# A change to a kernel

A Trainium2 kernel in Tile. Each change is traced through the code before it is run; then its result is given, and at the end why.

## The inputs

From the reference program:

~~~python
kernel_name = 'mk_adj_preln_d4_adj_256_d86bb6'
~~~

The reference program's inputs, by name, type and shape:

~~~text
x: float32 [128, 64, 256]
adj: float32 [64, 64]
L0_gnn_W1: float32 [512, 256]
L0_gnn_b1: float32 [512]
L0_gnn_g1: float32 [512]
L0_gnn_be1: float32 [512]
L0_gnn_W2: float32 [256, 512]
L0_gnn_b2: float32 [256]
L0_gnn_g2: float32 [256]
L0_gnn_be2: float32 [256]
L1_gnn_Wg0: float32 [256, 256]
L1_gnn_bg0: float32 [256]
L1_gnn_Wg1: float32 [256, 256]
L1_gnn_bg1: float32 [256]
L1_gnn_Wih: float32 [4, 1024, 256]
L1_gnn_Whh: float32 [4, 1024, 256]
L1_gnn_bih: float32 [4, 1024]
L1_gnn_bhh: float32 [4, 1024]
L2_gnn_Wqkv: float32 [256, 768]
L2_gnn_Wo: float32 [256, 256]
L3_gnn_W: float32 [256, 768]
~~~

## The kernel

This version passes the check below. Parts that the changes do not touch are left out, as marked.

~~~python
from contextlib import ExitStack
import concourse.bass as bass
import concourse.tile as tile
from concourse import mybir
from concourse.masks import make_identity
from concourse._compat import with_exitstack
F32 = mybir.dt.float32
AF = mybir.ActivationFunctionType
OP = mybir.AluOpType
AX = mybir.AxisListType
P = 128
EPS = 1e-5
# ... lines 13 to 36 left out
):
    nc = tc.nc
    B, T, D = x.shape
    H0 = w1t.shape[1]
    KD = D // P
# ... lines 42 to 44 left out
    SKIP = wih_t.shape[0]
    HEADS = 4
    HD = D // HEADS
    CH = 512
    NJ = CH // P
    NB = CH // T
    NCH = B * T // CH
    SUP = 2
    Q = P // 32
    assert 2 * T == P and D == 2 * P and HD * 2 == P and NCH % SUP == 0
# ... lines 55 to 57 left out
    res = ctx.enter_context(tc.tile_pool(name="res", bufs=1))
    small = ctx.enter_context(tc.tile_pool(name="small", bufs=4))
    def pool(name, bufs, side="left"):
        stack = ExitStack()
        return stack.enter_context(tc.tile_pool(name=name, bufs=bufs, side=side,
                                                reuse_waits="tile")), stack.close
    psum = []
    def banks_of(stage, **tags):
        if psum:
            psum.pop()[2]()
        stack = ExitStack()
        psum.append((stack.enter_context(tc.tile_pool(name=stage, bufs=1, space=bass.MemoryType.PSUM,
                                                      reuse_waits="tile")), tags, stack.close))
    def bank(name, tag="ps"):
        return psum[0][0].tile([P, CH], F32, tag=tag, name=name, bufs=psum[0][1][tag])
# ... lines 73 to 77 left out
    def rsqrt(dst, src, eps):
        nc.gpsimd.tensor_scalar(dst, src, eps, None, op0=OP.add)
        nc.gpsimd.tensor_tensor(dst, dst, mhalf[:, : dst.shape[1]], OP.pow)
# ... lines 81 to 89 left out
    def degrees(setup, others):
# ... lines 91 to 96 left out
        rsqrt(dinv, deg, 1.0)
        return dinv
    def normalized(setup, an, dinv):
        rows = setup.tile([P, P], F32, name="rows")
        nc.vector.tensor_scalar(rows, an, dinv, None, op0=OP.mult)
        pt = bank("pt_ahat")
        nc.tensor.transpose(pt[:, :P], rows, ident)
        return pt
    def masks(setup):
        causal = setup.tile([P, P], F32, name="causal")
        nc.gpsimd.affine_select(
            out=causal, in_=adj_bd, pattern=[[-1, P]], compare_op=OP.is_ge, fill=NEG, base=0,
            channel_multiplier=1,
        )
        for e in range(2):
            r = slice(e * T, (e + 1) * T)
            nc.vector.tensor_copy(mask2[r, :], causal[r, r])
            for i in range(2):
                nc.vector.tensor_scalar(mask3[r, i * T : (i + 1) * T], adj_bd[r, r], 0.0, NEG,
                                        op0=OP.is_equal, op1=OP.mult)
    def keep_busy(n, name):
        ps = bank(f"idle_{name}")
        for i in range(n):
            nc.tensor.transpose(ps[:, :P], ident, ident)
    def ln_stats(src, name, tiles=range(NJ)):
        n = len(tiles)
        st = small.tile([P, n, 6], F32, tag=f"ln_st{n}", name=f"st_{name}")
        mv = small.tile([P, n, 2], F32, tag=f"ln_mv{n}", name=f"mv_{name}")
        for i, j in enumerate(tiles):
            nc.vector.bn_stats(st[:, i, :], src[:, j, :])
            nc.vector.bn_aggr(mv[:, i, :], st[:, i, :])
        rstd = small.tile([P, n], F32, tag=f"ln_rstd{n}", name=f"rstd_{name}")
        rsqrt(rstd, mv[:, :, 1], EPS)
        return mv, rstd
    def ln_moments(src, name, tiles):
        n = len(tiles)
        st = small.tile([P, n, 6], F32, tag=f"ln_st{n}", name=f"st_{name}")
        mv = small.tile([P, n, 2], F32, tag=f"ln_mv{n}", name=f"mv_{name}")
        for i, j in enumerate(tiles):
            nc.vector.bn_stats(st[:, i, :], src[:, j, :])
            nc.vector.bn_aggr(mv[:, i, :], st[:, i, :])
            yield
        rstd = small.tile([P, n], F32, tag=f"ln_rstd{n}", name=f"rstd_{name}")
        rsqrt(rstd, mv[:, :, 1], EPS)
        yield mv, rstd
    def ln_apply(dst, src, mv, rstd, name, tiles=range(NJ), by_pool=False):
        n = len(tiles)
        nmr = small.tile([P, n], F32, tag=f"ln_nmr{n}", name=f"nmr_{name}")
        if by_pool:
            nc.gpsimd.tensor_tensor(nmr, mv[:, :, 0], rstd, OP.mult)
            nc.gpsimd.tensor_scalar(nmr, nmr, -1.0, None, op0=OP.mult)
        else:
            nc.vector.scalar_tensor_tensor(nmr, mv[:, :, 0], -1.0, rstd, op0=OP.mult, op1=OP.mult)
# ... lines 150 to 159 stand in the diff
            if j % 2:
                yield
    def half(r):
        return slice(r * T, (r + 1) * T)
    def aggregate(src, mat, name):
        banks = [bank(f"agg{e}_{name}").rearrange("p (k j t) -> p k j t", j=NJ, t=T) for e in range(2)]
        for j in range(NJ):
            for k in range(KD):
                for i in range(2):
                    for e in range(2):
                        f = slice(k * P + i * T, k * P + (i + 1) * T)
                        nc.tensor.matmul(banks[e][half(i), k, j, :], src[half(e), j, f],
                                         mat[half(e), half(e)], start=True, stop=True)
        return [ps.rearrange("p k j t -> p (k j) t") for ps in banks]
    def to_channels(dst, src, name):
        for k in range(KD):
            ps = bank(f"tc{k}_{name}")
            pv = ps.rearrange("p (a r h n) -> p h r a n", a=Q, r=2, h=2)
            for j in range(NJ):
                nc.tensor.transpose(pv[:, j // 2, j % 2], src[:, j, k * P : (k + 1) * P], ident)
            if k % 2 == 0:
                nc.vector.tensor_copy(dst[:, k, :], ps)
            else:
                nc.scalar.copy(dst[:, k, :], ps)
    def to_tokens(src, name):
        banks = [bank(f"at{h}_{name}") for h in range(NJ // 2)]
        for j in range(NJ):
            for k in range(KD):
                f = j % 2 * D + k * P
                nc.tensor.transpose(banks[j // 2][:, f : f + P], src(k, j), ident)
        return banks
    dram = ctx.enter_context(tc.tile_pool(name="dram", bufs=4, space=bass.MemoryType.DRAM))
    def put(mid, name, tag="far", bufs=12):
        far = dram.tile([P, Q, CH * KD // Q], F32, tag=tag, name=f"far_{name}", bufs=bufs)
        nc.sync.dma_start(far, mid)
        return far
    def get(dst, far):
        src = far.rearrange("(a t) b n -> b t a n", a=Q)
        for b in range(Q):
            nc.sync.dma_start(dst[b * 32 : (b + 1) * 32], src[b])
    def reorder(dst, far, pairs):
        for i in range(2):
            for e in range(2):
                q = 2 * i + e if pairs else 2 * e + i
                v = far.rearrange("(x y n) (z r) d -> x y n z (r d)", x=2, y=2, r=2)
                v = v.rearrange("e h n t d -> e t n h d") if pairs else v.rearrange(
# ... lines 206 to 214 left out
    def add_squares(dst, base, src):
        for h in range(2):
# ... lines 217 to 219 left out
            nc.vector.tensor_add(part(dst), part(base), src[:, q].rearrange("p q (n c) -> p q n c", c=32))
    def bn_steps(stats, bn, pool, name, biased):
        n = stats.shape[1]
        mv = pool.tile([P, n, 2], F32, name=f"mv_{name}")
        sc = pool.tile([P, n], F32, name=f"sc_{name}")
        sh = pool.tile([P, n], F32, name=f"sh_{name}")
        for m in range(n):
            one = slice(m, m + 1)
            nc.vector.bn_aggr(mv[:, m, :], stats[:, m, :, :].rearrange("p c s -> p (c s)"))
            rsqrt(sc[:, one], mv[:, m, 1:2], EPS)
            yield
            if not biased:
                nc.vector.tensor_add(mv[:, m, 0:1], mv[:, m, 0:1], bn[:, 0, one])
            nc.vector.tensor_mul(sc[:, one], sc[:, one], bn[:, 1, one])
            nc.vector.tensor_mul(sh[:, one], mv[:, m, 0:1], sc[:, one])
            nc.vector.tensor_sub(sh[:, one], bn[:, 2, one], sh[:, one])
            if not biased:
                nc.vector.scalar_tensor_tensor(sh[:, one], bn[:, 0, one], sc[:, one], sh[:, one],
                                               op0=OP.mult, op1=OP.add)
            yield sc, sh
# ... lines 240 to 257 left out
    z1, z1whole, h1, hs, aggs = {}, {}, {}, {}, {}
# ... lines 259 to 266 left out
    def shift0(c, late):
        for mv, rstd in late:
            nmr = small.tile([P, NJ], F32, tag=f"ln_nmr{NJ}", name=f"nmr_a{c}")
            nc.gpsimd.tensor_tensor(nmr, mv[:, :, 0], rstd, OP.mult)
            nc.gpsimd.tensor_scalar(nmr, nmr, -1.0, None, op0=OP.mult)
            shifts[c] = rstd, nmr
    def apply0(c, *tiles):
        if c >= NCH:
            return
        if c not in hs:
            hs[c] = l0.tile([P, NJ, D], F32, tag="h", name=f"h_{c}")
        rstd, nmr = shifts[c]
        for j in tiles:
            nc.scalar.activation(hs[c][:, j, :], xts[c][:, j, :], AF.Relu, bias=nmr[:, j : j + 1],
                                 scale=rstd[:, j : j + 1])
    def aggregate0(c, by_both=True):
        aggs[c] = l0.tile([P, KD, CH], F32, tag="agg", name=f"agg_{c}")
        dst = aggs[c].rearrange("p k (j e t) -> p e (k j) t", e=2, t=T)
        for e, ps in enumerate(aggregate(hs.pop(c), ahat_t, f"a{c}")):
# ... lines 286 to 294 left out
    def stats1(c, *ms):
        for m in ms:
            nc.vector.bn_stats(st1[:, m, c, :], z1[c][m])
# ... lines 298 to 349 left out
    def stats2(c, m):
        nc.vector.bn_stats(st2[:, m, c, :], z2[c][:, m, :])
    def new_h1(c):
        h1[c] = l0b.tile([P, KH, CH], F32, tag="h1", name=f"h1_{c}")
    class Seven2:
# ... lines 355 to 387 left out
        def stats(self, m):
            nc.vector.bn_stats(st2[:, m, self.c, :], z2[self.c][:, m, :])
    with tc.manual_schedule(engines={mybir.EngineType.PE, mybir.EngineType.DVE,
# ... lines 391 to 402 left out
        for c in range(2):
            hs[c] = l0.tile([P, NJ, D], F32, tag="h", name=f"h_{c}")
        nc.sync.dma_start(bn1_sb, bn1)
        others = setup.tile([P, P], F32, name="others")
        nc.vector.tensor_scalar(others, ident, -1.0, 1.0, op0=OP.mult, op1=OP.add)
# ... lines 408 to 410 left out
        stats = [ln_stats(xts[0], "a00", parts[0])]
# ... lines 412 to 418 left out
        stats.append(next(late))
        ln_apply(hs[0], xts[0], *stats[0], "a00", parts[0])
        nc.vector.tensor_scalar(ahat_t, pt[:, :P], dinv, None, op0=OP.mult)
        ln_apply(hs[0], xts[0], *stats[1], "a01", parts[1])
        stats = [ln_stats(xts[1], "a10", parts[0])]
        aggregate0(0)
        stats.append(ln_stats(xts[1], "a11", parts[1]))
        for i in range(2):
            ln_apply(hs[1], xts[1], *stats[i], f"a1{i}", parts[i])
        keep_busy(8, "c")
        load0(2)
        third = ln_stats(xts[2], "a2")
        agg = aggs.pop(0)
        new_z1(0)
        for m in range(KH):
            if 2 * m == KH:
                aggregate0(1)
                hs[2] = l0.tile([P, NJ, D], F32, tag="h", name="h_2")
                ln_apply(hs[2], xts[2], *third, "a2")
# ... lines 438 to 456 left out
    with tc.manual_schedule(engines={mybir.EngineType.PE, mybir.EngineType.DVE,
# ... lines 458 to 462 left out
        for _ in range(NJ):
# ... lines 464 to 483 left out
        more = sums_of(w2_sums, w2_sb.rearrange("p (i k) (m f) -> p i m k f", i=2, m=KD))
        for c in range(2, NCH - 1):
# ... lines 486 to 517 left out
            if c > 6 and more:
                more.pop(0)()
# ... lines 520 to 554 left out
    with tc.manual_schedule(engines={mybir.EngineType.PE}):
# ... lines 556 to 602 left out
        def weight_sums(p, q):
            w = stage.tile([P, 16, P], F32, tag="ws", name=f"ws_{p}_{q}", bufs=2)
            for i, src in enumerate((wih_t, whh_t)):
                nc.sync.dma_start(
                    w[:, 8 * i : 8 * i + 4, :].rearrange("p (k c) f -> p k (c f)", k=KD),
                    src[p - 1].rearrange("(k p) f -> p k f", p=P)[:, :, q * D : (q + 1) * D])
# ... lines 609 to 614 left out
            for at, n, src in ((0, 1, 0), (1, 7, 2), (8, 6, 10)):
                nc.sync.dma_start(far[:, at : at + n], w[:, src : src + n])
# ... lines 617 to 620 left out
    with tc.manual_schedule(engines={mybir.EngineType.PE, mybir.EngineType.DVE,
# ... lines 622 to 624 left out
        for c in range(2, NCH - 1):
# ... lines 626 to 645 left out
            if z:
                z.stats(0)
# ... lines 648 to 662 left out
            if z:
                z.stats(1)
# ... lines 665 to 684 left out
        a.stats(0)
# ... lines 686 to 688 left out
        a.stats(1)
    tc.no_sync_barrier()
    with tc.manual_schedule(engines={mybir.EngineType.PE}):
        c = NCH - 1
        banks = product2([c], False)
        for m in range(KD):
            nc.vector.bn_stats(st2[:, m, c, :], banks[c, m])
# ... lines 696 to 702 left out
    xs = {}
    w1, close_w1 = pool("w1", 1)
    l1, close_l1 = pool("l1", 2)
    l1r, close_l1r = pool("l1r", 2, "right")
# ... lines 707 to 715 left out
    def load_single():
        rest = l1.tile([P, KD, CH], F32, tag="cell", name="wih1_rest", bufs=1)[:, 0, : 3 * P]
# ... lines 718 to 729 left out
    coming = [(p, q) for _ in range(NCH // SUP) for p in range(2, SKIP + 1) for q in GATES]
    wsets = {}
    def load_sets(n):
        for _ in range(min(n, len(coming))):
# ... lines 734 to 737 left out
    def scaled(y, c, m):
# ... lines 739 to 742 left out
        else:
            nc.vector.tensor_scalar(y[:, m, :], z2[c][:, m, :], sc2[:, one], sh2[:, one],
                                    op0=OP.mult, op1=OP.add)
    def conv_tile(c):
        t = l1.tile([P, KD * CH], F32, tag="cv", name=f"cv_{c}", bufs=2)
# ... lines 748 to 772 left out
    def to_hT(c, e, ps):
        hT = hTs[c // SUP].rearrange("p k (t i j e) -> p i e k j t", i=SUP, j=NJ, e=2)[:, c % SUP]
        for k in range(KD):
            nc.scalar.activation(hT[:, e, k], ps.rearrange("p (k j) t -> p k j t", k=KD)[:, k], AF.Relu)
    def first_convolutions(c):
        xt = early[:, c].rearrange("p k n -> p (k n)").rearrange("p (j d) -> p j d", d=D)
        nc.sync.dma_start(xt, xr[c])
        y, h = conv_tile(c)
        for m in range(KD):
            scaled(y, c, m)
        banks = to_tokens(lambda k, j: y[:, k, j * P : (j + 1) * P], f"b{c}")
        yield
        xs[c] = res.tile([P, NJ, D], F32, tag=f"r{c}", name=f"xs_{c}")
        parts, stats = [range(2 * i, 2 * i + 2) for i in range(2)], []
        for i, ps in enumerate(banks):
            t = slice(2 * i, 2 * i + 2)
            nc.vector.tensor_add(xs[c][:, t, :], xt[:, t, :], ps.rearrange("p (j d) -> p j d", d=D))
            stats.append(ln_stats(xs[c], f"b{c}{i}", parts[i]))
            if not i:
                yield
        for i, part in enumerate(parts):
            ln_apply(h, xs[c], *stats[i], f"b{c}{i}", part)
            yield
        for e, ps in enumerate(aggregate(h, adjt_bd, f"b{c}")):
            if e:
                nc.scalar.copy(by_batch(y)[:, e], ps)
            else:
                nc.vector.tensor_copy(by_batch(y)[:, e], ps)
        yield
        v = early[:, SUP + c]
        bounded(v, product_v(c, y))
        yield
        biased(h, product_u(c, v))
        yield
        for e, ps in enumerate(aggregate(h, adjt_bd, f"c{c}")):
            to_hT(c, e, ps)
        yield
    def convolutions(c):
        y, h = conv_tile(c)
        for m in range(KD):
            scaled(y, c, m)
        yield
        mid = res.tile([P, Q, CH * KD // Q], F32, tag=f"r{c}", name=f"ym_{c}")
        for k in range(KD):
            nc.vector.transpose(
                mid.rearrange("p b (j k c) -> p k j b c", j=NJ, k=KD)[:, k],
                y[:, k, :].rearrange("p (j b t) -> p j b t", b=Q, t=32))
        far = put(mid, f"y{c}")
        dst = y.rearrange("p k (q n) -> p (k q) n", q=2)
        get(dst, far)
        xs[c] = res.tile([P, NJ, D], F32, tag=f"r{c}", name=f"xs_{c}")
        nc.sync.dma_start(xs[c], xr[c])
# ... lines 825 to 832 stand in the diff
        for e, ps in enumerate(banks):
            nc.vector.tensor_copy(by_batch(y)[:, e], ps)
        yield
        banks = product_v(c, y)
        yield
        bounded(y, banks)
        yield
        banks = product_u(c, y)
        yield
        biased(h, banks)
        yield
        banks = aggregate(h, adjt_bd, f"c{c}")
        yield
        for e, ps in enumerate(banks):
            to_hT(c, e, ps)
            yield
    BLOCKS = {1: (0, 7), 2: (1, 8), 3: (6, 13), 4: (2, 9), 5: (3, 10), 6: (4, 11), 7: (5, 12)}
    def columns_x(p, hv):
        nw, nb = hv.shape[2] // p, hv.shape[3]
        odd = nw % 2
        inner = nb // 2 if odd else nb
        def tokens(k, s, j):
            v = hv[:, k, s : s + (nw - 1) * p + 1 : p, :]
            if odd:
                return v[:, :, j * inner : (j + 1) * inner]
            return v[:, j * nw // 2 : (j + 1) * nw // 2, :]
        return nw, nb, inner, tokens
    def operands_x(p, hv, name, s):
        nw, nb, inner, tokens = columns_x(p, hv)
        m = nw * nb // 2
        t = l1.tile([P, 2 * CH], F32, tag="xd", name=f"xd_{name}_{s}", bufs=3)
        t = [t[:, i * m : (i + 1) * m].rearrange("p (a b) -> p a b", b=inner) for i in range(4)]
        b = {(k, j): tokens(k, s, j) for k in range(KD) for j in range(2)}
        for f in differences(nc.gpsimd, t, b[0, 0], b[0, 1], b[1, 0], b[1, 1]):
            f()
        return {5: t[0], 6: t[1], 7: t[2], 4: t[3], 1: b[0, 0], 2: b[1, 0], 3: b[1, 1]}
    def lstm(p, hv, name, follows, ox, ending):
        nw, nb, inner, tokens = columns_x(p, hv)
        n = nb * nw
        m = n // 2
        bs = bias[:, p - 1, :]
        odd = nw % 2
        def cols(s):
            return slice(s, s + (nw - 1) * p + 1, p)
        def folded(t):
            return t.rearrange("p (a b) -> p a b", b=inner)
        def columns_of(t):
            return t.rearrange("p (j a b) -> p j a b", j=2, b=inner)
        def natural(t):
# ... lines 882 to 891 stand in the diff
            nc.scalar.activation(gate(q, c, part), src, AF.Tanh if q == 2 else AF.Sigmoid,
                                 bias=bs[:, q * KD + c : q * KD + c + 1])
        halves = [slice(0, m), slice(m, n)]
        every = slice(0, n)
        def new_state(s, c, part, engine=nc.vector):
            if s < p - 1:
                nc.vector.tensor_mul(hn[:, c, part], gate(3, c, part), gate(2, c, part))
            elif part == every:
                nc.vector.tensor_mul(natural(hv[:, c, cols(s), :]), columns_of(gate(3, c)),
                                     columns_of(gate(2, c)))
            else:
                j = halves.index(part)
                engine.tensor_tensor(tokens(c, s, j), folded(gate(3, c, part)),
                                     folded(gate(2, c, part)), OP.mult)
        b = {(k, j): hn[:, k, halves[j]] for k in range(KD) for j in range(2)}
        dh = differences(nc.vector, [hd[:, i, :m] for i in range(4)], b[0, 0], b[0, 1], b[1, 0], b[1, 1])
        oh = {i: folded(a) for i, a in {1: b[0, 0], 2: b[1, 0], 3: b[1, 1], 4: hd[:, 3, :m],
                                        5: hd[:, 0, :m], 6: hd[:, 1, :m], 7: hd[:, 2, :m]}.items()}
        class First:
            def __init__(self, q, tags):
                self.q, self.ps = q, [bank(f"{t}{q}_{name}_{i}", t) for i, t in enumerate(tags)]
            def psum(self, kind):
                return self.ps[kind in (5, 3)][:, m:n] if kind in (2, 3) else self.ps[kind in (5, 3)][:, :m]
            def product(self, kind):
                nc.tensor.matmul(folded(self.psum(kind)), wsets[p, self.q][:, BLOCKS[kind][0], :], ox[0][kind],
                                 start=kind in (1, 5), stop=True, skip_group_check=True)
            def copy(self, c, j, kind):
                nc.scalar.copy(gate(self.q, c, halves[j]), self.psum(kind))
            def add(self, dst, a, kind):
                nc.vector.tensor_add(gate(self.q, dst[0], halves[dst[1]]),
                                     gate(self.q, a[0], halves[a[1]]), self.psum(kind))
        firsts = [First(q, tags) for q, tags in ((0, "yz"), (2, "yz"), (3, "xx"))]
        def all_first(*fs):
            for f in fs:
                for u in firsts:
                    f(u)
        def made(kind):
            return lambda u: u.product(kind)
        all_first(made(1), lambda u: u.copy(0, 0, 1), made(5), lambda u: u.copy(1, 1, 5))
        yield
        all_first(made(2), lambda u: u.add((0, 0), (0, 0), 2), made(3), made(6), lambda u: u.add((0, 1), (1, 1), 6),
                  made(7), lambda u: u.add((1, 1), (1, 1), 7), lambda u: u.add((0, 1), (0, 1), 3), made(4),
# ... lines 934 to 941 stand in the diff
        nc.vector.tensor_mul(cells[:, 1, :n], gate(0, 1), gate(2, 1))
        nc.scalar.activation(gate(2, 1), cells[:, 1, :n], AF.Tanh)
        new_state(0, 1, every)
        dh[1]()
        dh[2]()
        class Unit:
            def __init__(self, q, s):
                self.q, self.s = q, s
                self.banks, self.of = {}, {1: "x", 6: "x", 7: "x", 4: "x", 5: "y", 2: "z", 3: "z"}
            def psum(self, kind):
                return self.banks[self.of[kind]][:, m:n] if kind == 3 else self.banks[self.of[kind]][:, :m]
            def product(self, kind, parts="xh"):
                tag = self.of[kind]
                for part in parts:
                    first = tag not in self.banks
                    if first:
                        self.banks[tag] = bank(f"{tag}{self.q}_{name}_{self.s}", tag)
                    i = "xh".index(part)
                    nc.tensor.matmul(folded(self.psum(kind)), wsets[p, self.q][:, BLOCKS[kind][i], :],
                                     (ox[self.s] if part == "x" else oh)[kind], start=first,
                                     stop=(part == "h"), skip_group_check=True)
            def copy(self, kind):
                nc.scalar.copy(gate(self.q, kind // 5, halves[kind // 5]), self.psum(kind))
            def add(self, dst, a, kind):
                nc.vector.tensor_add(gate(self.q, *dst), gate(self.q, *a), self.psum(kind))
            def c11(self):
                self.add((0, halves[0]), (0, halves[0]), 2)
            def v5(self):
                self.add((0, halves[1]), (1, halves[1]), 3)
            def u4(self):
                self.add((0, halves[1]), (1, halves[1]), 6)
            def c12(self):
                self.add((0, halves[1]), (0, halves[1]), 3)
            def u5(self):
                self.add((0, halves[1]), (0, halves[1]), 6)
            def c22(self):
                self.add((1, halves[1]), (1, halves[1]), 7)
            def act(self, part):
                if part == 0:
                    act(self.q, 0, every, gate(self.q, 0))
                elif part == 1:
                    act(self.q, 1, halves[1], gate(self.q, 1, halves[1]))
                else:
                    act(self.q, 1, halves[0], self.psum(4))
        def each(us, *fs):
            for f in fs:
# ... lines 988 to 996 left out
        for s in range(1, p):
            last = s == p - 1
            B = [Unit(q, s) for q in (1, 3)]
            if not last:
# ... lines 1001 to 1009 left out
            if last:
                load_sets(2)
            nc.gpsimd.tensor_mul(gates[:, 0, :, :n], gates[:, 0, :, :n], gates[:, 2, :, :n])
            each(B, pe(1), do("copy", 1))
            each(B[:1], pe(2), do("v5"), do("c11"))
            if not last:
# ... lines 1016 to 1018 left out
            if last:
                each(B[1:], pe(3))
            A = [] if last else [Unit(q, s + 1) for q in (0, 2)]
            each(A, pe(5, "x"))
            def cell(c, part):
                nc.vector.tensor_mul(cells[:, c, part], cells[:, c, part], gate(1, c, part))
                nc.vector.tensor_add(cells[:, c, part], cells[:, c, part], gate(0, c, part))
                nc.scalar.activation(gate(2, c, part), cells[:, c, part], AF.Tanh)
            each(B[:1], do("u5"), do("act", 0))
            if last:
# ... lines 1029 to 1031 left out
                cell(0, every)
            else:
                each(B[1:], do("u5"), do("act", 0))
                each(B, pe(7))
                cell(0, every)
# ... lines 1037 to 1040 left out
            if not last:
# ... lines 1042 to 1045 left out
            cell(1, halves[1])
            B[1].act(2)
            cell(1, halves[0])
            new_state(s, 1, halves[1])
            if not last:
                dh[1]()
            new_state(s, 1, halves[0], nc.gpsimd if follows and last else nc.vector)
            if last:
                load_sets(2)
                ending()
            else:
                dh[2]()
            yield
    def residual(c, hT):
        i = c % SUP
        mid = l1r.tile([P, Q, CH * KD // Q], F32, tag="g", name=f"hm_{c}", bufs=3)
        for k in range(KD):
            for e in range(2):
                nc.vector.transpose(
                    mid.rearrange("p (e h) (j k c) -> p k e j h c", e=2, j=NJ, k=KD)[:, k, e],
                    hT[:, k, :].rearrange("p (h t i j e) -> p i e j h t", h=Q // 2, i=SUP, j=NJ,
                                          e=2)[:, i, e])
        far = put(mid, f"h{c}")
        yield
        dst = hT[:, i, :].rearrange("p (q n) -> p q n", q=Q)
        get(dst, far)
        yield
        add_squares(xs[c], xs[c], dst)
        yield
    KINDS1 = {1: 0, 2: 1, 4: 2, 5: 3, 6: 4, 7: 5, 3: 6}
    def blocks(sc, hv):
        def tokens(k, j):
            if sc:
                return hv[:, k, j * T // 2 : (j + 1) * T // 2, :].rearrange("p t b -> p (t b)")
            return hv[:, k, :, j * NB : (j + 1) * NB]
        return {(k, j): tokens(k, j) for k in range(KD) for j in range(2)}
    def block_sums(b, name):
        t = []
        for i in range(2):
            part = l1.tile([P, 2 * CH], F32, tag="xd", name=f"xd_{name}_{i}", bufs=3)
            for v in (part[:, :CH], part[:, CH:]):
                wide = b[0, 0].shape[1:]
                t.append(v.rearrange("p (a b) -> p a b", b=wide[1]) if len(wide) > 1 else v)
        a = b[0, 0], b[0, 1], b[1, 0], b[1, 1]
        for f in differences(nc.vector, t, *a)[:1] + differences(nc.gpsimd, t, *a)[1:]:
            f()
        return t
# ... lines 1093 to 1101 stand in the diff
        def at(g, c, j):
            return (more if j else cells)[:, c, :m] if g == 2 else gates[:, 2 * g + j, c, :m]
        right = {1: b[0, 0], 2: b[1, 0], 3: b[1, 1]}
        ys, xs_ = [[bank(f"{n}_{name}_{g}", tag) for g, tag in enumerate(tags)]
                   for n, tags in (("y1", "yyz"), ("x1", "zxx"))]
        def ps(g, kind):
            return (ys if kind in (2, 5, 3) else xs_)[g][:, :m]
        def product(kind):
            for g in range(3):
                nc.tensor.matmul(folded(ps(g, kind)), wih1[:, g, KINDS1[kind], :], right[kind],
                                 start=kind in (2, 5, 1), stop=True, skip_group_check=True)
        def act(g, c, j, src=None):
            q = GATES[g]
            nc.scalar.activation(at(g, c, j), at(g, c, j) if src is None else src,
                                 AF.Tanh if q == 2 else AF.Sigmoid,
                                 bias=bs[:, q * KD + c : q * KD + c + 1])
        def cell(engine, c, j):
            engine.tensor_tensor(at(0, c, j), at(0, c, j), at(1, c, j), OP.mult)
        def tanh(c, j):
            nc.scalar.activation(at(0, c, j), at(0, c, j), AF.Tanh)
        def state(c, j):
            nc.vector.tensor_mul(b[c, j], folded(at(2, c, j)), folded(at(0, c, j)))
        def copy(dst, kind):
            for g in range(3):
                nc.scalar.copy(at(g, *dst), ps(g, kind))
        def add(dst, kind):
            for g in range(3):
                nc.vector.tensor_add(at(g, *dst), at(g, *dst), ps(g, kind))
        product(2)
        copy((0, 0), 2)
        begun = bool(t)
        if not begun:
            yield
            t = block_sums(b, name)
        right.update(zip((5, 6, 7, 4), t))
        product(1)
        add((0, 0), 1)
        for g in range(3):
            act(g, 0, 0)
        cell(nc.gpsimd, 0, 0)
        if begun:
            yield
        product(5)
        copy((1, 1), 5)
        tanh(0, 0)
        product(6)
        copy((0, 1), 6)
        state(0, 0)
        yield
        product(3)
        add((0, 1), 3)
        for g in range(3):
            act(g, 0, 1)
        cell(nc.gpsimd, 0, 1)
        product(7)
        add((1, 1), 7)
        act(0, 1, 1)
        tanh(0, 1)
        act(1, 1, 1)
        act(2, 1, 1)
        state(0, 1)
        cell(nc.vector, 1, 1)
        yield
        product(4)
        act(0, 1, 0, ps(0, 4))
        tanh(1, 1)
        act(1, 1, 0, ps(1, 4))
        act(2, 1, 0, ps(2, 4))
        cell(nc.vector, 1, 0)
        tanh(1, 0)
        state(1, 1)
        state(1, 0)
# ... lines 1174 to 1179 stand in the diff
        def ending(p):
            if p < SKIP:
                operands[p + 1] = {s: operands_x(p + 1, hv, names[p + 1], s) for s in range(2)}
            elif sc < NCH // SUP - 1:
                nxt = hTs[sc + 1].rearrange("p k (t b) -> p k t b", t=T)
                operands[1] = block_sums(blocks(sc + 1, nxt), f"{sc + 1}_1")
        yield from single(blocks(sc, hv), names[1], operands.pop(1, None), lambda: ending(1))
        for p in range(2, SKIP + 1):
            yield from lstm(p, hv, names[p], p == SKIP and sc < NCH // SUP - 1, operands.pop(p),
                            lambda: ending(p))
    def new_hT(sc):
        hTs[sc] = l1r.tile([P, KD, SUP * CH], F32, tag="hT", name=f"hT_{sc}")
    st, steps = {}, {}
    def step(f):
        steps[f.__name__] = f
    def norm(c, l):
        st[c, "n" + l] = ln_stats(xs[c], f"n{l}_{c}")
    def apply(c, l, h):
        st[c, "h" + l] = h
        ln_apply(h, xs[c], *st.pop((c, "n" + l)), f"n{l}_{c}")
    def transposes(c, l, hT):
        st[c, "hT" + l] = hT.rearrange("p k (a n) -> p k a n", n=P)
        to_channels(hT, st[c, "h" + l], f"n{l}_{c}")
    far2 = {}
    def to_pairs(c):
        far = put(xs[c], f"n{c}")
        yield
        reorder(xs[c], far, True)
# ... lines 1208 to 1215 stand in the diff
        channel_squares(mid, h)
        far2[c] = put(mid, f"n2{c}", tag=f"n2{c}", bufs=1)
        yield
    def load2(c, hT):
# ... lines 1220 to 1232 stand in the diff
                                     mybir.EngineType.SP}):
        new_hT(0)
        early = l1.tile([P, 4, KD, CH], F32, tag="gates", name="early", bufs=1)
        convs = {c: (convolutions if c >= SUP else first_convolutions)(c) for c in range(NCH)}
        aheads = {c: ahead(c) for c in range(NCH - SUP)}
        for n, i in enumerate(START):
            if n == 5:
                nc.vector.tensor_add(c2, c2_ps[:, :D], bg1_sb)
                nc.vector.tensor_add(bias, bias, bias2)
            for at, fill, name in ((6, 16, "d"), (9, 6, "e"), (10, 6, "f")):
                if n == at:
                    keep_busy(fill, name)
            next(convs[i])
            if n == 1:
                singles = load_single()
                next(singles)
                load_sets(6)
            if n == 9:
                next(singles)
    banks_of("psum1", x=2, y=2, z=2, ps=2)
    tc.no_sync_barrier()
# ... lines 1254 to 1259 stand in the diff
                for n in places:
                    todo.setdefault(n, []).append(unit)
            if sc < last:
                for i in range(SUP):
                    units((CONV if sc else FIRST)[i], convs[(sc + 1) * SUP + i])
                new_hT(sc + 1)
            if sc:
                for i in range(SUP):
                    units(RESIDUAL[i], residual((sc - 1) * SUP + i, hTs[sc - 1]))
            else:
# ... lines 1270 to 1276 stand in the diff
            if sc + 1 < last:
                for i in range(SUP):
                    units(BEGUN[i], convs[(sc + 2) * SUP + i])
            n = -1
            for mark in lstms(sc, hTs[sc]):
                n = n + 0.5 if mark else int(n) + 1
                for u in todo.pop(n, ()):
                    next(u)
                if sc == last and n in IDLE:
                    keep_busy(IDLE[n], f"l{n}")
                if sc == last and n == 8:
                    new_hT(sc + 1)
                    for c in range(SUP):
                        load2(c, hTs[sc + 1][:, c, :].rearrange("p (q n) -> p q n", q=Q))
            assert not todo
    close_l1()
    close_w1()
    banks_of("psum2", ps=8)
    w2p, close_w2 = pool("w2", 1)
    l2, close_l2 = pool("l2", 2)
    wqv_sb = w2p.tile([P, KD, 2 * D], F32, name="wqv_sb")
    nc.sync.dma_start(wqv_sb, products_far)
    wqk_sb, wvo_sb = wqv_sb[:, :, :D], wqv_sb[:, :, D:]
    w3_sb = w2p.tile([P, KD, 3 * D], F32, name="w3_sb")
    nc.sync.dma_start(w3_sb, w3.rearrange("(k p) f -> p k f", p=P))
    def project_v(dst, hT, w, first, name, pairs=range(NJ // 2)):
        for t in pairs:
            ps = bank(f"v_{name}_{t}").rearrange("p (j d) -> p j d", d=D)
            for i in range(2):
                j = 2 * t + i
                for k in range(KD):
                    nc.tensor.matmul(ps[:, i, :], hT[:, k, j, :], w[:, k, first : first + D], start=(k == 0),
                                     stop=(k == KD - 1))
            nc.scalar.copy(dst[:, 2 * t : 2 * t + 2, :], ps)
    def project_t(m, hT, w, name):
        ps = bank(f"p{m}_{name}")
        for k in range(KD):
            nc.tensor.matmul(ps.rearrange("p (a n) -> p a n", n=P), w[:, k, m * P : (m + 1) * P],
                             hT[:, k], start=(k == 0), stop=(k == KD - 1))
        return ps
    def shifted(s, n, name):
        mx = small.tile([P, n], F32, tag=f"mx{n}", name=f"mx_{name}")
        nc.vector.tensor_reduce(mx, s, AX.X, OP.max)
        nc.gpsimd.tensor_tensor(s, s, mx[:, :, None].to_broadcast([P, n, T]), OP.subtract)
    def sums(s, n, name):
        sm = small.tile([P, n], F32, tag=f"sm{n}", name=f"sm_{name}")
        nc.vector.tensor_reduce(sm, s, AX.X, OP.add)
        return sm
    def divided(s, sm, n, name):
        rs = small.tile([P, n], F32, tag=f"rs{n}", name=f"rs_{name}")
        nc.vector.reciprocal(rs, sm)
        nc.vector.tensor_mul(s, s, rs[:, :, None].to_broadcast([P, n, T]))
    def transposed(dst, src, n, name):
        for b in range(0, n, NJ):
            w = min(n - b, NJ)
            ps = bank(f"tr_{name}_{b}")
            for i in range(w):
                nc.tensor.transpose(
                    ps[:, i * P : (i + 1) * P],
                    src[:, 2 * (b + i) : 2 * (b + i) + 2, :].rearrange("p r t -> p (r t)"), ident)
# ... lines 1337 to 1369 left out
    def score2(c):
# ... lines 1371 to 1378 left out
        nc.vector.scalar_tensor_tensor(s, ps, float(D) ** -0.5,
                                       mask2[:, None, :].to_broadcast([P, NJ, T]),
                                       op0=OP.mult, op1=OP.add)
# ... lines 1382 to 1394 left out
    def out2(c):
# ... lines 1396 to 1403 left out
        for r in range(2):
            nc.vector.tensor_add(pairs(xs[c], r), pairs(xs[c], r), ps[r])
    @step
    def keep(c):
        st[c, "far"] = put(xs[c], f"x{c}")
# ... lines 1409 to 1499 left out
    def norm3a(c):
        t = [small.tile([P, NJ, i], F32, tag=f"ln_{i}_4", name=f"st{i}_n3_{c}") for i in (6, 2)]
        st[c, "stats"] = t
        stats_of(c, range(2))
    def stats_of(c, tiles):
        stats, mv = st[c, "stats"]
        for j in tiles:
            nc.vector.bn_stats(stats[:, j, :], xs[c][:, j, :])
            nc.vector.bn_aggr(mv[:, j, :], stats[:, j, :])
    @step
    def norm3b(c):
        stats_of(c, range(2, NJ))
        mv = st.pop((c, "stats"))[1]
        rstd = small.tile([P, NJ], F32, tag="ln_rstd4", name=f"rstd_n3_{c}")
        rsqrt(rstd, mv[:, :, 1], EPS)
        st[c, "n3"] = mv, rstd
# ... lines 1516 to 1529 left out
    def masked(sv, ps):
        nc.vector.scalar_tensor_tensor(sv, ps, float(HD) ** -0.5,
                                       mask3[:, None, :].to_broadcast([P, ps.shape[1], 2 * T]),
                                       op0=OP.mult, op1=OP.add)
# ... lines 1534 to 1559 left out
    def products3(ps, att, v, t):
        for hd in range(HEADS):
            f = slice(hd * HD, (hd + 1) * HD)
            for e in range(2):
                for r in range(2):
                    nc.tensor.matmul(ps[r][half(e), f], att[half(r), t * HEADS + hd, half(e)],
# ... lines 1566 to 1580 left out
    def table(c):
        nc.scalar.activation(small.tile([P, 1], F32, tag="table", name="table"),
                             hTs[last][:, 0, :1], AF.Exp)
    ends = {NCH - SUP + i: residual(NCH - SUP + i, hTs[NCH // SUP - 1]) for i in range(SUP)}
# ... lines 1585 to 1587 left out
    def halves(f):
# ... lines 1589 to 1598 left out
    @halves
# ... lines 1600 to 1602 left out
    @halves
    def sum3(c, t):
        st[c, "sm3", t] = sums(st[c, "s3", t], N3, f"3{t}_{c}")
    @halves
    def divide3(c, t):
        divided(st[c, "s3", t], st[c, "sm3", t], N3, f"3{t}_{c}")
    @halves
# ... lines 1610 to 1622 left out
    @halves
# ... lines 1624 to 1627 left out
    @halves
# ... lines 1629 to 1644 left out
    FIRST = """table+0 load2+2 q2+0 copyq2+0 res1+14 res1+15 v2a+0 v2b+0 score2+0 res1+14 res1+15
# ... lines 1646 to 1650 left out
    LAST = """exp3-2 sum3-2 load3+0 divide3-2 qa-1 q5-1 c11-1 v3a-1 qb-1 c12-1 qc-1 turn3-2 qd-1 out3-2
# ... lines 1652 to 1654 left out
    assert (NCH, SUP) == (16, 2)
# ... lines 1656 to 1659 left out
    with tc.manual_schedule(engines={mybir.EngineType.PE, mybir.EngineType.DVE,
                                     mybir.EngineType.Activation, mybir.EngineType.Pool,
                                     mybir.EngineType.SP}):
        run(FIRST, 0)
# ... lines 1664 to 1667 left out
        run(THIRD, SUP + 1)
        run(ROUND.replace("exp3-3 q2+0 copyq2+0", "q2+0 copyq2+0 exp3-3"), SUP + 2)
        for c in range(SUP + 3, NCH - SUP - 1):
            run(ROUND, c)
        for c in range(NCH - SUP - 1, NCH - 1):
            run(NORM, c)
        run(ROUND.replace("load2+1", "").replace("qd-2", "qd-2 sums_h-1"), NCH - 1)
        run(LAST, NCH - 1)
# ... lines 1676 to 1678 left out
    psum.pop()[2]()
def kernel(**inputs):
# ... lines 1681 to 1708 left out
    for name, v in device.items():
        v = np.ascontiguousarray(v)
        arrays[f"in_{name}_dram"] = v
        args.append(nc.dram_tensor(f"in_{name}_dram", v.shape, mybir.dt.from_np(v.dtype),
                                   kind="ExternalInput").ap())
    args.append(nc.dram_tensor("out_dram", a["x"].shape, F32, kind="ExternalOutput").ap())
# ... lines 1715 to 1718 left out
~~~

## The check

Each version is built for the chip and then run in the instruction-level simulator with its race detector on. The run must end, and the outputs must be finite and agree with the reference within bounds. A version can fail by a data race, a semaphore race, a deadlock, NaN or inf, wrong values, a read of memory that it has not written, or a refusal by the build. The simulator fills memory that was never written with NaN and refuses most reads of bytes that still belong to an earlier tile. Tile gives a tile its slot at its first write; tiles of one tag take their slots in the order in which the code first writes them, while other ready work may be reordered; a deadlock over slots is found when the kernel is built.

## Change 1, to the kernel above

~~~diff
--- before.py
+++ after.py
@@ -150,10 +150,22 @@
         for i, j in enumerate(tiles):
             nc.scalar.activation(dst[:, j, :], src[:, j, :], AF.Relu, bias=nmr[:, i : i + 1],
                                  scale=rstd[:, i : i + 1])
+    def norm_halves(src, name):
+        st = small.tile([P, NJ, 6], F32, tag=f"ln_st{NJ}", name=f"st_{name}")
+        mv = small.tile([P, NJ, 2], F32, tag=f"ln_mv{NJ}", name=f"mv_{name}")
+        for j in range(NJ):
+            nc.vector.bn_stats(st[:, j, :], src[:, j, :])
+            nc.vector.bn_aggr(mv[:, j, :], st[:, j, :])
+            if j == NJ // 2 - 1:
+                yield
+        rstd = small.tile([P, NJ], F32, tag=f"ln_rstd{NJ}", name=f"rstd_{name}")
+        nmr = small.tile([P, NJ], F32, tag=f"ln_nmr{NJ}", name=f"nmr_{name}")
+        rsqrt(rstd, mv[:, :, 1], EPS)
+        nc.gpsimd.tensor_tensor(nmr, mv[:, :, 0], rstd, OP.mult)
+        nc.gpsimd.tensor_scalar(nmr, nmr, -1.0, None, op0=OP.mult)
+        yield rstd, nmr
     def apply_halves(dst, src, stats, name):
-        mv, rstd = stats
-        nmr = small.tile([P, NJ], F32, tag=f"ln_nmr{NJ}", name=f"nmr_{name}")
-        nc.vector.scalar_tensor_tensor(nmr, mv[:, :, 0], -1.0, rstd, op0=OP.mult, op1=OP.mult)
+        rstd, nmr = stats
         for j in range(NJ):
             nc.scalar.activation(dst[:, j, :], src[:, j, :], AF.Relu, bias=nmr[:, j : j + 1],
                                  scale=rstd[:, j : j + 1])
@@ -825,8 +837,8 @@
         yield
         add_squares(xs[c], xs[c], dst)
         yield
-        stats = ln_stats(xs[c], f"b{c}")
-        yield
+        for stats in norm_halves(xs[c], f"b{c}"):
+            yield
         yield from apply_halves(h, xs[c], stats, f"b{c}")
         banks = aggregate(h, adjt_bd, f"b{c}")
         yield
@@ -882,10 +894,7 @@
             if odd:
                 return t.rearrange("p a (j b) -> p j a b", j=2)
             return t.rearrange("p (j a) b -> p j a b", j=2)
-        gates = l1.tile([P, 4, KD, CH], F32, tag="gates", name=f"gates_{name}", bufs=1)
-        cells = l1.tile([P, KD, CH], F32, tag="cell", name=f"cell_{name}", bufs=1)
-        hn = l1.tile([P, KD, CH], F32, tag="hs", name=f"hs_{name}", bufs=1)
-        hd = l1.tile([P, 4, CH // 2], F32, tag="hd", name=f"hd_{name}", bufs=1)
+        gates, cells, hn, hd = lstm_tiles
         def gate(q, c, part=slice(0, n)):
             return gates[:, q, c, part]
         def act(q, c, part, src):
@@ -934,8 +943,8 @@
                   lambda u: act(u.q, 0, every, gate(u.q, 0)))
         nc.vector.tensor_mul(cells[:, 0, :n], gate(0, 0), gate(2, 0))
         nc.scalar.activation(gate(2, 0), cells[:, 0, :n], AF.Tanh)
-        all_first(lambda u: act(u.q, 1, halves[1], gate(u.q, 1, halves[1])),
-                  lambda u: act(u.q, 1, halves[0], u.psum(4)))
+        all_first(lambda u: act(u.q, 1, halves[0], u.psum(4)),
+                  lambda u: act(u.q, 1, halves[1], gate(u.q, 1, halves[1])))
         new_state(0, 0, every)
         dh[0]()
         yield "a"
@@ -1093,9 +1102,7 @@
     def single(b, name, t, ending):
         m = CH
         wide = b[0, 0].shape[1:]
-        gates = l1.tile([P, 4, KD, CH], F32, tag="gates", name=f"gates_{name}", bufs=1)
-        cells = l1.tile([P, KD, CH], F32, tag="cell", name=f"cell_{name}", bufs=1)
-        more = l1.tile([P, KD, CH], F32, tag="hs", name=f"hs_{name}", bufs=1)
+        gates, cells, more, _ = lstm_tiles
         bs = bias[:, 0, :]
         def folded(a):
             return a.rearrange("p (a b) -> p a b", b=wide[1]) if len(wide) > 1 else a
@@ -1174,6 +1181,7 @@
         ending()
         yield
     operands = {}
+    lstm_tiles = []
     def lstms(sc, hT):
         hv = hT.rearrange("p k (t b) -> p k t b", t=T)
         names = [f"{sc}_{p}" for p in range(SKIP + 1)]
@@ -1208,8 +1216,8 @@
         yield
     def ahead(c):
         yield from to_pairs(c)
-        stats = ln_stats(xs[c], f"n2_{c}")
-        yield
+        for stats in norm_halves(xs[c], f"n2_{c}"):
+            yield
         h = l1r.tile([P, NJ, D], F32, tag="g", name=f"h2_{c}", bufs=3)
         yield from apply_halves(h, xs[c], stats, f"n2_{c}")
         mid = l1r.tile([P, Q, CH * KD // Q], F32, tag="g", name=f"nm_{c}", bufs=3)
@@ -1220,13 +1228,14 @@
         get(hT, far2[c])
         st[c, "hT2"] = hT.rearrange("p a (k n) -> p k a n", k=KD)
     RESIDUAL = (0, 3, 5.5), (2, 5, 8.5)
-    CONV = (3, 4, 5, 5.5, 7, 8, 9, 10, 10), (5, 6, 9.5, 11, 11.5, 13, 14, 15, 15.5, 17, 18, 20)
-    BEGUN = (11, 11, 14.5, 17, 19, 21), (17.5, 19, 21)
-    FIRST = (1, 2, 3, 3, 4, 4, 5, 5.5, 7, 8, 9, 10, 10), (1, 2, 4.5, 5, 6, 9.5, 11, 11.5, 13, 14, 15, 15.5, 17, 18, 20)
+    CONV = (3, 4, 5, 5.5, 7, 8, 9, 10, 10), (5, 5, 6, 9.5, 11, 11.5, 13, 14, 15, 15.5, 17, 18, 20)
+    BEGUN = (11, 11, 14.5, 17, 17, 20, 21), (17.5, 19, 21)
+    FIRST = (1, 1, 1, 2, 3, 4, 4, 5, 5.5, 7, 8, 9, 10, 10), (1, 2, 4.5, 5, 5, 6, 9.5, 11, 11.5, 13, 14, 15, 15.5, 17, 18, 20)
     AHEAD = (6, 7), (9, 10)
-    LATE = (4.5, 5.5, 9, 9.5), (9, 11, 12, 19.5)
+    LATE = (4.5, 4.5, 5.5, 9, 19.5), (9, 9.5, 11, 12, 21)
+    LAST = (4.5, 4.5, 5.5, 9, 9.5), (9.5, 9.5, 10, 11, 11.5)
     IDLE = {5: 4, 7: 18, 9: 10, 13: 14, 15: 8}
-    FINAL = (6, 7, 11, 12, 15, 15.5), (9, 10, 15, 16, 17, 17.5)
+    FINAL = (6, 7, 11, 11, 12, 15, 15.5), (9, 10, 13, 13, 16, 17, 17.5)
     START = (0, 1, 0, 0, 0, 1, 0, 1, 1, 0, 0, 1, 1, 0, 1, 2, 2)
     tc.no_sync_barrier()
     with tc.manual_schedule(engines={mybir.EngineType.PE, mybir.EngineType.DVE, mybir.EngineType.Pool,
@@ -1254,6 +1263,8 @@
     with tc.manual_schedule(engines={mybir.EngineType.PE, mybir.EngineType.DVE, mybir.EngineType.Pool,
                                      mybir.EngineType.Activation, mybir.EngineType.SP}):
         last = NCH // SUP - 1
+        lstm_tiles += [l1.tile(shape, F32, tag=tag, name=f"l_{tag}", bufs=1) for tag, shape in (
+            ("gates", [P, 4, KD, CH]), ("cell", [P, KD, CH]), ("hs", [P, KD, CH]), ("hd", [P, 4, CH // 2]))]
         for sc in range(last + 1):
             todo = {}
             def units(places, unit):
@@ -1270,7 +1281,7 @@
                 units([0], convs[1])
             if sc > 1:
                 for i in range(SUP):
-                    units(LATE[i], aheads[(sc - 2) * SUP + i])
+                    units((LAST if sc == last else LATE)[i], aheads[(sc - 2) * SUP + i])
             if sc:
                 for i in range(SUP):
                     units((FINAL if sc == last else AHEAD)[i], aheads[(sc - 1) * SUP + i])
~~~

### Trace

1. Inventory of the diff, in order.
 - `norm_halves`: new generator using small tags `ln_st4`, `ln_mv4`, `ln_rstd4`, `ln_nmr4` (bufs=4). It has one bare yield after j=1, then yields `(rstd, nmr)`.
 - `apply_halves`: takes `(rstd, nmr)` ready made; the DVE op that made `nmr` goes.
 - `convolutions` and `ahead`: one step of statistics becomes two.
 - `lstm` and `single`: the per-call tiles of tags `gates`, `cell`, `hs`, `hd` become one set, `lstm_tiles`, made once before the `sc` loop.
 - `all_first`: the two last activations swap.
 - Place tables: CONV[1], BEGUN[0], FIRST, LATE and FINAL change; LAST is new and used at `sc == last`.

2. Does the generator hand over the right value? `for stats in norm_halves(...): yield` binds None at the first trip and the tuple at the second, then the generator ends with `stats` still the tuple. The caller yields twice. `st` and `mv` are written at j=0,1 in the first step and j=2,3 in the second; `rsqrt` reads `mv[:, :, 1]` only after j=3. Every column has its writer.

3. Operands of the new `nmr`: `nc.gpsimd.tensor_tensor(nmr, mv[:, :, 0], rstd, OP.mult)` and the in-place multiply by -1.0 stay in SBUF, [128,4] each, so the Pool engine's ban on PSUM is not touched. `shift0` has the same pair in the same form. The value is -(mean·rstd), as before. Pool to Pool through SBUF is ordered by Tile's semaphores, as are Pool to ACT for `bias` and `scale`. The removed DVE op carried only its own dependencies; its consumer now depends on Pool.

4. Are the step counts right? `convolutions` now yields: scaled 1, load 2, squares 3, statistics 4 and 5, apply 6 and 7, aggregate 8, copy 9, product_v 10, bounded 11, product_u 12, biased 13, aggregate 14, to_hT 15 and 16.
 - First of each pair: BEGUN[0] has 7 and CONV[0] has 9, total 16.
 - Second: 3 + 13 = 16.
 - Chunk 2: START holds two 2s and FIRST[0] has 14, total 16. Chunk 3: FIRST[1] has 16.
 No `next` runs past the end, and no step is missed.

5. `ahead` yields: to_pairs 2, statistics 2, apply 2, put 1, total 7. AHEAD 2 + LATE 5 = 7 for both; AHEAD 2 + LAST 5 = 7 for chunks 10 and 11; FINAL has 7 for chunks 12 and 13. All counts agree.

6. Does every place exist, so that `assert not todo` holds? Part of the yields in `lstm` is left out. The places given are all values the passing tables use: 1, 4.5, 5, 9.5, 10, 11.5, 13, 17, 19.5, 20, 21. The printed yields depend on p and s, not on `sc`, so 21 at sc=6 is reached as it was for BEGUN at earlier sc. On the printed lines the assertion holds.

7. Could the small pool deadlock, since issue order is fixed? For sc 2 to 6, rstd and nmr are first written for late0 at 4.5, conv1 at 5, late1 at 9.5, conv0 at 17. Their last reads are at 9, 9.5, 12 and 21. At most three are live among four slots, and the next round's late0 finds its slot released. The st and mv tiles come at 4.5, 5, 9, 17 and end at 4.5, 5, 9.5, 17. At sc=7 the rstd pairs are 4.5–9, 9.5–11, 11–15, 13–17, so again no fifth live tile.

8. Tag `g` (bufs=3) has the largest schedule change: `nm` of late0 moves from 9.5 to 19.5, so h2 of late0 lives longer. Order for sc 2 to 6: hm0 at 0, hm1 at 2, h2_0 at 5.5, h2_1 at 11, nm0 at 19.5, nm1 at 21. Within one round, with the slots named as they are taken: s0, s1, s2, s0, s1, s2.
 - h2_1 waits for hm0's put, issued at 0.
 - nm0 waits for hm1's put, issued at 2.
 - nm1 waits for h2_0, last read by nm0's `channel_squares`, issued earlier.
 - The next hm0 takes whichever slot comes free first, nm0's after its put or h2_1's after nm1's squares, both issued earlier.
 Every wait points backwards. At sc=7: hm0, hm1, h2_0 5.5, nm0 9.5, h2_1 10, nm1 11.5, h2_12 12, nm12 15.5, h2_13 16, nm13 17.5. Here nm1 reuses h2_0's slot after nm0 read it, and nm12 reuses h2_1's after nm1. At place 9.5, nm0 goes first because LAST[0] is registered before LAST[1].

9. Does the later put of `far2` come too late? `load2` at sc=7, n=8 reads `far2[0]` and `far2[1]`, put at sc=2 under their own tags. Chunks 10 to 13 are put within sc=7, before the next phase.

10. Moved conv steps: conv0 applies at 20 and 21, aggregation at 3 in the next sc, unchanged. Chunk 2 of FIRST has squares and statistics at 1, apply at 2 and 3, aggregate at 4. From aggregation on, the places equal the old ones, so the order of the two `ps` PSUM banks among these units does not move.

11. Shared LSTM tiles: shapes match each removed allocation ([P,4,KD,CH], two of [P,KD,CH], [P,4,CH//2]). `lstm_tiles` is bound before `lstms` runs and filled in the same function scope, so the closures see it. Tags `gates` and `cell` have an earlier tile each. `early` is last read through `product_u(c, v)` in step 7 of `first_convolutions`; chunk 1 has seven 1s in START, and its step at n=0 reads only `h`. `wih1_rest` belongs to `load_single`, whose two printed `next` calls are both earlier; its body is left out. So the slots become free before the first write by `single`.

12. Does dropping the reallocation open a race between p and p+1? Writes such as `u.copy(0, 0, 1)` into `gates` follow reads by DVE and Pool in the preceding call. The tile is now the same, so Tile sees those WAR and RAW pairs through its access history and emits waits. Reads remain on columns the same call wrote: `single` writes `at(g,c,j)` by copy or act before use; `lstm` writes `gate(...,:n)` first. Stale contents are not consumed.

13. The `all_first` swap: act of `halves[0]` reads `psum(4)`; `made(4)` is printed before both. It writes `gate(q,1,halves[0])`, disjoint from `halves[1]`, which the other act reads and writes in place. No printed add reads (1,0) in between. `product(4)` waits on nothing issued after it, and ACT's PSUM reads against PE or DVE are serialised per bank by Tile.

14. The name `LAST` is later rebound to a string before `run(LAST, ...)`, after the loop is finished; FIRST already did this.

15. Weighing: counts close and slot waits point backwards. The riskiest new access is `nm0` at 19.5 in tag `g`, closed by hm1's put issued at n=2 and by `bufs=3`. Residual doubt lies in left-out lines, such as another caller of `apply_halves`. The forecast is that it will pass.

Verdict before the run: it passes the check (chance of passing: 88 in 100).

### Result

The version passed the check.

## Why change 1 passed

A near version deadlocked:

~~~text
DeadlockException: Deadlock detected!
Tile nm_12_13482 (needed by I-13483, InstStreamTranspose from kernel.py::224) is waiting for a slot of tag 'g' of pool 'l1r' (bufs=3); all of that tag's slots are held by h2_10_12817, h2_11_13182, h2_12_13273.
If the tiles on a line above must be live at the same time, raise bufs= for their tag or give some of them another tag.
  line 1725, in kernel: with tile.TileContext(nc) as tc:
~~~

From that version to this one:

~~~diff
--- before.py
+++ after.py
@@ -1234,6 +1234,7 @@
     AHEAD = (6, 7), (9, 10)
     LATE = (4.5, 4.5, 5.5, 9, 19.5), (9, 9.5, 11, 12, 21)
+    LAST = (4.5, 4.5, 5.5, 9, 9.5), (9.5, 9.5, 10, 11, 11.5)
     IDLE = {5: 4, 7: 18, 9: 10, 13: 14, 15: 8}
-    FINAL = (6, 7, 9, 9.5, 12, 15, 15.5), (9, 10, 11, 11.5, 16, 17, 17.5)
+    FINAL = (6, 7, 11, 11, 12, 15, 15.5), (9, 10, 13, 13, 16, 17, 17.5)
     START = (0, 1, 0, 0, 0, 1, 0, 1, 1, 0, 0, 1, 1, 0, 1, 2, 2)
     tc.no_sync_barrier()
@@ -1281,5 +1282,5 @@
             if sc > 1:
                 for i in range(SUP):
-                    units(LATE[i], aheads[(sc - 2) * SUP + i])
+                    units((LAST if sc == last else LATE)[i], aheads[(sc - 2) * SUP + i])
             if sc:
                 for i in range(SUP):
~~~

The place that the near version broke is tag `g` of pool `l1r` (`bufs=3`) in the last round, sc = 7. `ahead` writes `h2` at its fifth step. At its seventh `channel_squares(mid, h)` writes `nm` and reads `h2` for the last time. So an `h2` slot comes back only after its own `nm`.

In the near version chunks 10 and 11 still took LATE. `h2_10` was written at 5.5 and `h2_11` at 11, but `nm_10` came only at 19.5 and `nm_11` at 21. FINAL put `h2_12` at 12 and `nm_12` at 15.5. The message names exactly these: `nm_12` waits while `h2_10`, `h2_11` and `h2_12` hold all slots. The releases need `nm_10`, `nm_11` and `nm_12`, all behind or equal to the waiter in the scheduled order.

`units((LAST if sc == last else LATE)[i], ...)` prevents that. LAST gives `nm_10` at 9.5, `h2_11` at 10 and `nm_11` at 11.5, all before `h2_12` at 12 and `nm_12` at 15.5. FINAL then places `h2_13` at 16. In that order only one `h2` tile is live at a time.

In rounds 2 to 6 no third `h2` exists, so LATE's 19.5 and 21 are safe there. The slot rule comes from the message; the order comes from the code.

On a chip. No chip run of this version is shown, and a pass in the simulator leaves that open.

The trace in hindsight. The forecast was right. Step 8 decided it: it listed the `g` tiles in issue order for both kinds of round, with 5.5, 9.5, 10, 11.5, 12, 15.5, 16 and 17.5 for sc = 7, and all eight places recount correctly. Step 15 named `nm0` at 19.5 as the riskiest; the near run shows that place together with `nm1` at 21 is fatal at sc = 7, where LAST avoids both, and the version that passed keeps them in rounds 2 to 6.

Step 7 is false in "For sc 2 to 6 ... conv0 at 17": BEGUN runs under `sc + 1 < last`, so at sc = 6 no `conv0` tile is written; the load is lighter there and the conclusion stands.

Steps 6 and 11 leaned on left-out yields in `lstm` and on the body of `load_single`; the pass settles for this check that the places exist and the slots come free.

To carry over. When units of a fixed issue order are moved to later places, list per round the first write and last read of every tile of a shared tag, including the last round, where extra units join. A tile's slot returns only after its own consumer, so that consumer must come before the write that needs the slot.
